# A change to a kernel

A Trainium2 kernel in raw Bass. Each change is traced through the code before it is run; then its result is given, and at the end why.

## The inputs

The reference program's inputs, by name, type and shape:

~~~text
L0_attn_x: float32 [2, 1024, 128]
L0_attn_wq: float32 [16, 64, 128]
L0_attn_wk: float32 [16, 64, 128]
L0_attn_wv: float32 [16, 64, 128]
L0_attn_wo: float32 [128, 1024]
L0_ffn_Wqkv: float32 [6, 128, 3072]
L0_ffn_q_scale: float32 [6, 64]
L0_ffn_k_scale: float32 [6, 64]
L0_ffn_Wo: float32 [6, 1024, 128]
L0_ffn_ln_g: float32 [6, 128]
L0_ffn_ln_b: float32 [6, 128]
L0_ffn_W1: float32 [6, 128, 682]
L0_ffn_b1: float32 [6, 682]
L0_ffn_W2: float32 [6, 341, 128]
L0_ffn_b2: float32 [6, 128]
L1_attn_norm_w: float32 [128]
L1_attn_Wq: float32 [128, 1024]
L1_attn_Wkv: float32 [128, 2048]
L1_attn_Wo: float32 [1024, 128]
L1_attn_q_gamma: float32 [16, 64]
L1_attn_k_gamma: float32 [16, 64]
L1_ffn_router_w: float32 [16, 128]
L1_ffn_bias: float32 [16]
L1_ffn_gate_w: float32 [16, 128, 128]
L1_ffn_up_w: float32 [16, 128, 128]
L1_ffn_down_w: float32 [16, 128, 128]
L1_ffn_sh_gate_w: float32 [128, 256]
L1_ffn_sh_up_w: float32 [128, 256]
L1_ffn_sh_down_w: float32 [256, 128]
~~~

## The kernel

This version passes the check below. Parts that the changes do not touch are left out, as marked.

~~~python
from contextlib import ExitStack
import numpy as np
import concourse.bass as bass
from concourse import mybir
from concourse.alu_op_type import AluOpType as ALU
F32 = mybir.dt.float32
F32R = mybir.dt.float32r
BF16 = mybir.dt.bfloat16
ACT = mybir.ActivationFunctionType
AX = mybir.AxisListType
P = 128
B, S, D = 2, 1024, 128
# ... lines 13 to 15 left out
PAIRS = H // 2
# ... lines 17 to 21 left out
CH = 512
NCH = N // CH
# ... lines 24 to 31 left out
BANK = 512
START = 4
# ... lines 34 to 39 left out
    def __init__(self, engine, sem, start=0):
        self.engine, self.sem, self.start, self.count = engine, sem, start, 0
# ... lines 42 to 45 left out
def start_semaphores(nc, stage, sems):
    with nc.sbuf_tensor(stage + "_scratch", [P, len(sems)], F32) as scratch, nc.Block() as block:
        @block.gpsimd
        def _(pool):
            for i, sem in enumerate(sems):
                nc.gpsimd.memset(scratch[:, i:i + 1], 0.0).then_inc(sem, START)
# ... lines 52 to 57 left out
def tensors(ctx, nc, prefix):
    def sb(name, shape, dt=F32):
        return ctx.enter_context(nc.sbuf_tensor(prefix + name, shape, dt))
    def ps(name, shape, dt=F32):
        return ctx.enter_context(nc.psum_tensor(prefix + name, shape, dt))
    def sem(name):
        return ctx.enter_context(nc.semaphore(prefix + name))
    return sb, ps, sem
def norm_statistics(nc, dve, link, x, stats, mv, count):
    for t in range(count):
        last = nc.vector.bn_stats(stats[:, t, :], x[:, t, :])
    link(last)
    for t in range(count):
        last = nc.vector.bn_aggr(mv[:, t, :], stats[:, t, :])
    link(last)
def load_and_norm(nc, m, d):
    HT = NT // 2
    with ExitStack() as ctx:
        sb, ps, sem = tensors(ctx, nc, "n0_")
# ... lines 77 to 84 left out
        x_first, x_second, ident_in, const_in, ready, dchain, veps_ready, rstd_ready, xn_ready, xnT_ps = map(sem, (
            "x_first", "x_second", "ident_in", "const_in", "ready", "dchain", "veps_ready", "rstd_ready", "xn_ready",
            "xnT_ps"))
        xT_ready, zeros = sem("xT_ready"), sem("zeros")
        block = ctx.enter_context(nc.Block())
        @block.sync
        def _(sp):
            tokens = d["x"].rearrange("(t p) d -> p t d", p=P)
            sp.dma_start(m.x[:, 0:HT, :], tokens[:, 0:HT, :]).then_inc(x_first, 16)
            sp.dma_start(m.x[:, HT:NT, :], tokens[:, HT:NT, :]).then_inc(x_second, 16)
# ... lines 95 to 116 left out
        def _(dve):
            chain = Chain(dve, dchain)
            def statistics(h):
                half = slice(h * HT, (h + 1) * HT)
                norm_statistics(nc, dve, chain.link, m.x[:, half, :], stats[:, half, :], mv[:, half, :], HT)
                nc.vector.tensor_scalar(veps[:, half], mv[:, half, 1], LN_EPS, None, ALU.add).then_inc(veps_ready, 1)
# ... lines 123 to 126 left out
            for t in range(NT):
                if t % HT == 0:
                    dve.wait_ge(rstd_ready, t // HT + 1)
                nc.vector.tensor_scalar(xn[:, t, :], m.x[:, t, :], mv[:, t, 0:1], rstd[:, t:t + 1],
                                        ALU.subtract, ALU.mult).then_inc(xn_ready, 1)
# ... lines 132 to 152 left out
def causal_attention(nc, m, d):
    TB = S // P
    UNITS = B * TB
# ... lines 156 to 167 left out
    with ExitStack() as ctx:
        sb, ps, sem = tensors(ctx, nc, "a0_")
        wa, wb, wo = m.a_wa, m.a_wb, m.a_wo
# ... lines 171 to 175 left out
        OT = sb("OT", [P, CH])
# ... lines 177 to 187 left out
        psO = ps("psO", [P, BANK])
# ... lines 189 to 191 left out
        (s_ps, max_done, least_done, diff_done, exp_done, factor_done, sum_done, scale_done,
         norm_done, t_ps, ev_act, ev_dve, pv_ps, ot_ready, pm_ps, pm_out, zeroed, cleared,
         rot_done) = sems = [sem(name) for name in names]
        wa_in, wb_in, wo_in = m.wa_in, m.wb_in, m.wo_in
        start_semaphores(nc, "a0", sems + [wa_in, wb_in, wo_in])
        W = H * DH
# ... lines 198 to 201 left out
        def use(g, i):
            return START + 6 + g * UNITS + i
# ... lines 204 to 210 left out
        def _(sp):
# ... lines 212 to 216 left out
            for g in range(0, PAIRS):
# ... lines 218 to 220 left out
                sp.dma_start(wo[:, :], d["a_wo"][bass.ds(g, 1)].rearrange("g f d -> (g f) d")).then_inc(wo_in, 16)
# ... lines 222 to 227 left out
        def _(pe):
# ... lines 229 to 245 left out
            def transposes(g, i, r):
                qi, o = i % TB, group(i, r)
                if r % 2 == 0:
                    pe.wait_ge(norm_done, START + g * NCK + chunk(i, r // 2) + 1)
                who = owner[(o - 2) % NG]
                pe.wait_ge(ev_act if who == "a" else ev_dve, START + g * owner.count(who) + by(who, o - 1) - by(who, -TAIL))
                js = range(2 * r, min(2 * r + 2, qi + 1))
                for x, (e, j) in enumerate((e, j) for e in range(2) for j in js):
                    last = nc.tensor.transpose(psT[:, o % 2, x * P:(x + 1) * P], prob[:, i % 4, e, j * P:(j + 1) * P],
                                               m.ident[:, :])
                last.then_inc(t_ps, 1)
            def values(g, k, kts):
# ... lines 258 to 261 left out
                if kts[0] == 0:
                    pe.wait_ge(ot_ready, START + 4 * g + k + 1)
# ... lines 264 to 270 left out
            def project(n, w, b, x, c):
# ... lines 272 to 275 left out
                else:
                    for j in range(4):
                        tokens = slice(b * S + c * CH + j * P, b * S + c * CH + (j + 1) * P)
                        last = nc.tensor.matmul(psM[:, j * P:(j + 1) * P], m.xnT[:, tokens], w[:, 2, :], start=True, stop=True)
                    last.then_inc(pm_ps, 1)
            def project_out(n, g, k):
                pe.wait_ge(pm_out, n)
                pe.wait_ge(ot_ready, START + 4 * g + k + 2)
                nc.tensor.matmul(psM[:, :], wo[:, :], OT[:, :], start=True, stop=True).then_inc(pm_ps, 1)
# ... lines 285 to 289 left out
            pe.wait_ge(cleared, START + 2)
# ... lines 291 to 336 left out
        def _(act):
# ... lines 338 to 357 left out
            def factors(g, i):
                act.wait_ge(diff_done, START + g * LARGE + large(i) + 1)
                nc.scalar.activation(factor[:, i % 2, :, :], diff[:, i % 2, :, :], ACT.Exp).then_inc(factor_done, 1)
            def heads_out(g, k):
                act.wait_ge(pv_ps, START + 4 * g + k + 2)
                act.wait_ge(pm_ps, use(g, 4 * (k + 1)) + 1)
                nc.scalar.activation(OT[:, :], psO[:, :], ACT.Copy).then_inc(ot_ready, 1)
# ... lines 365 to 405 left out
            nc.scalar.activation(OT[:, :], psO[:, :], ACT.Copy).then_inc(ot_ready, 1)
        @block.gpsimd
        def _(pool):
            def normalise(g, i, c):
                n = width(i, c)
                pool.wait_ge(scale_done, START + g * UNITS + i + 1)
                nc.gpsimd.tensor_tensor(prob[:, i % 4, :, c * CH:c * CH + n], prob[:, i % 4, :, c * CH:c * CH + n],
                                        spread(scale[:, i % 2, c, :], 2, n), ALU.mult).then_inc(norm_done, 1)
# ... lines 414 to 426 left out
            nc.gpsimd.tensor_tensor(m.rot[:, :, :, :], m.rot_base[:, :, :, :], spread(m.rot_scale[:, :, :], 1, S // P),
                                    ALU.mult).then_inc(rot_done, 1)
# ... lines 429 to 433 left out
        def _(dve):
# ... lines 435 to 438 left out
            def add_out(n, k):
                dve.wait_ge(pm_ps, n + 1)
                cols = slice(k % 4 * CH, (k % 4 + 1) * CH)
                v.tensor_tensor(m.branchT[:, cols], m.branchT[:, cols], psM[:, :], ALU.add).then_inc(pm_out, 1)
# ... lines 443 to 454 left out
            def scales(g, i):
                dve.wait_ge(exp_done, START + g * 2 * NCK + 2 * chunk(i + 1))
                dve.wait_ge(norm_done, START + g * NCK + chunk(i - 1))
                if chunks_of[i] == 1:
                    v.reciprocal(scale[:, i % 2, 0, :], rsum[:, i % 2, 0, :]).then_inc(scale_done, 1)
                    return
                u = START + g * 3 * LARGE + 3 * large(i)
                dve.wait_ge(factor_done, START + g * LARGE + large(i) + 1)
# ... lines 463 to 465 left out
                v.tensor_tensor(total[:, i % 2, :], parts[:, i % 2, 0, :], parts[:, i % 2, 1, :], ALU.add).then_inc(sum_done, 1)
                dve.wait_ge(sum_done, u + 2)
                v.reciprocal(rinv[:, i % 2, :], total[:, i % 2, :]).then_inc(sum_done, 1)
# ... lines 469 to 475 left out
            v.memset(V[:, TB:NT, :], 0.0).then_inc(cleared, 1)
            v.memset(OT[:, :], 0.0).then_inc(cleared, 1)
# ... lines 478 to 502 left out
class Turns:
# ... lines 504 to 511 left out
        last = [(n, name) for n in range(4, 20) for name in self.WITH_FFN[n % 4]
                if n < 15 or n == 15 and name[0] not in "kq" or n > 15 and name[0] in "FBGUY"]
# ... lines 514 to 527 left out
    def bank(self, region, n, name):
        return self.regions[region].index((n, name)) % 2
# ... lines 530 to 538 left out
def windowed_layers(nc, m, d):
    W = H * DH
# ... lines 541 to 543 left out
    with ExitStack() as ctx:
        sb, ps, sem = tensors(ctx, nc, "b_")
        w_raw = sb("w_raw", [P, 3 * W])
        w_hi, w_lo, xs_hi, xs_lo = m.w_hi, m.w_lo, m.xs_hi, m.xs_lo
        wo = sb("wo", [P, PAIRS, D])
# ... lines 549 to 567 left out
        OT = m.xnT[:, W:2 * W].rearrange("p (h t) -> p h t", t=P)
# ... lines 569 to 585 left out
        (x_in, wo_in, ffn_in, scale_in, v_ps, k_ps, q_ps, sq_done, rot_done, ss_done,
         khat_done, v_ready, win_even, win_odd, tr_ps, tr_act, tr_dve, s_ps, max_done, sub_done, exp_done, sums_done, sum_done,
         o_ps, norm_done, halo_done, pchain, fxT_ready, fstat_done, frstd_done, fshift_done, fx_ready, table_done,
         fchain) = sems = [sem(name) for name in names]
        win_in = (win_even, win_odd)
        raw_in, w_upper, w_split, xs_upper, xs_ready = early = (m.raw_in, m.w_upper, m.w_split, m.xs_upper, m.xs_ready)
        start_semaphores(nc, "b", sems + list(early))
# ... lines 593 to 603 left out
        def _(sp):
            def load_raw(layer):
                sp.dma_start(w_raw[:, :], d["b_wqkv"][bass.ds(layer, 1)].rearrange("l d f -> (l d) f")).then_inc(raw_in, 16)
            def load_wo(layer):
                sp.dma_start(wo[:, :, :], d["b_wo"][bass.ds(layer, 1)].rearrange("l p h d -> (l p) h d")).then_inc(wo_in, 16)
# ... lines 609 to 641 left out
            sp.wait_ge(ss_done, START + 2 * LAYERS * NT)
# ... lines 643 to 651 left out
        def _(pe):
# ... lines 653 to 782 left out
            def heads(region, layer, n, g):
                pe.wait_ge(norm_done, tile(layer, n) + 1)
                transpose4(take(region, layer, n, f"o{g}"), lambda j: o[:, 4 * g + j, :, :].rearrange("p e f -> p (e f)"))
            def project_out(region, layer, n):
                dst = take(region, layer, n, "w")
                pe.wait_ge(tr_act, turns.number(region, layer, n, "o1", "act"))
                if n % NT == 0:
                    pe.wait_ge(wo_in, START + 16 * layer + n // NT * 16 + 16)
                for hp in range(PAIRS):
                    mm = nc.tensor.matmul(dst[:, 0:P], wo[:, hp, :], OT[:, hp, :], start=hp == 0, stop=hp == PAIRS - 1)
                mm.then_inc(tr_ps, 1)
# ... lines 794 to 809 left out
        def _(act):
# ... lines 811 to 817 left out
            def square(layer, n, what):
                x = "kq".index(what)
                act.wait_ge((k_ps, q_ps)[x], tile(layer, n) + 1)
                act.wait_ge(ss_done, START + 2 * (tile(layer, n) - START) + x - 1)
# ... lines 822 to 875 left out
            def slot(region, layer, n, project_next=True, scores_next=True, ffn=True, attend=True, shifted=True):
                f = n % 4 if ffn else None
                split = n == 13 and region == "body"
# ... lines 879 to 941 left out
        def _(dve):
# ... lines 943 to 946 left out
            def rotate(layer, n, what, part):
# ... lines 948 to 962 left out
                else:
                    nc.vector.tensor_tensor(t2[:, x, :].rearrange("p (h c f) -> p h c f", c=2, f=DH // 2),
                                            src[:, :, ::-1, :], sin, ALU.mult).then_inc(rot_done, 1)
            def norms(layer, n, what):
# ... lines 967 to 969 left out
                nc.vector.tensor_reduce(ss[:, x, :], sq[:, x, :].rearrange("p (h f) -> p h f", f=DH), AX.X, ALU.add)\
                    .then_inc(ss_done, 1)
# ... lines 972 to 982 left out
            def row_sums(layer, n):
# ... lines 984 to 987 left out
                nc.vector.reciprocal(rr[:, :], rs[:, :]).then_inc(sum_done, 1)
            def weighted(region, layer, n):
                dve.wait_ge(sum_done, tile(layer, n) + 1)
                dve.wait_ge(o_ps, tile(layer, n) + 3)
                nc.vector.tensor_tensor(o[:, :, :, :].rearrange("p h e f -> p e h f"),
                                        psD[:, :].rearrange("p (e h f) -> p e h f", e=2, f=DH),
                                        spread(rr[:, :].rearrange("p (e h) -> p e h", e=2), 3, DH),
                                        ALU.mult).then_inc(norm_done, 1)
            def residual(region, layer, n):
# ... lines 997 to 999 left out
                bank = 1 if entering else turns.bank(region, n, "w")
# ... lines 1001 to 1003 left out
            def ffn_statistics(region, layer, n):
# ... lines 1005 to 1016 left out
                nc.vector.tensor_tensor(veps[:, :], veps[:, :], mv[:, :, 1], ALU.add).then_inc(fstat_done, 1)
            def ffn_offsets(layer, n):
                dve.wait_ge(frstd_done, chunk(layer, n // 4 - 1) + 1)
                nc.vector.scalar_tensor_tensor(out=shift[:, :], in0=mv[:, :, 0], scalar=-1.0, in1=rstd[:, :],
                                               op0=ALU.mult, op1=ALU.mult).then_inc(fshift_done, 1)
            def gated(region, layer, n, i):
# ... lines 1023 to 1025 left out
                nc.vector.scalar_tensor_tensor(out=hid[0:width, i, :], in0=psC[0:width, turns.bank(region, n, f"U{i}"), :],
                                               scalar=cols[0:width, 3 + i:4 + i], in1=hid[0:width, i, :],
                                               op0=ALU.add, op1=ALU.mult).then_inc(tr_dve, 1)
            def ffn_out(region, layer, n):
# ... lines 1030 to 1033 left out
                nc.vector.scalar_tensor_tensor(out=m.xa[:, a:a + CH], in0=psC[:, turns.bank(region, n, "Y"), :], scalar=b2,
                                               in1=m.xb[:, a:a + CH], op0=ALU.add, op1=ALU.add).then_inc(tr_dve, 1)
            def slot(region, layer, n, project_next=True, scores_next=True, ffn=True, attend=True):
                f = n % 4 if ffn else None
                split = n == 13 and region == "body"
# ... lines 1039 to 1089 left out
        def _(pool):
            def chain(layer, n):
                return START + 4 + 6 * (tile(layer, n) - START + 1)
            def add(layer, n, what):
                x = "kq".index(what)
                pool.wait_ge(rot_done, START + 2 * (tile(layer, n) - START) + x + 1)
                nc.gpsimd.tensor_tensor(t1[:, x, :], t1[:, x, :], t2[:, x, :], ALU.add).then_inc(pchain, 1)
            def clamp(layer, n, what):
                x = "kq".index(what)
                pool.wait_ge(ss_done, START + 2 * (tile(layer, n) - START) + x + 1)
# ... lines 1100 to 1105 left out
            def normed(layer, n, what, count):
                x, u = "kq".index(what), n % 2
                pool.wait_ge(pchain, count)
                nc.gpsimd.tensor_tensor(hat[:, u, 1 - x, :].rearrange("p (hp e f) -> p e hp f", e=2, f=DH),
                                        t1[:, x, :].rearrange("p (e hp f) -> p e hp f", e=2, f=DH),
                                        spread(rn[:, x, :].rearrange("p (e hp) -> p e hp", e=2), 3, DH),
                                        ALU.mult).then_inc(khat_done, 1)
# ... lines 1113 to 1168 left out
def second_norm(nc, m, d):
    with ExitStack() as ctx:
        sb, ps, sem = tensors(ctx, nc, "n1_")
# ... lines 1172 to 1186 left out
        (in_, dchain, x_ps, stat_done, pow_done, offset_done, xn_ready, xr_ready, n_ps, n_ready, r_ps, r_ready, logits_ps,
         score_done) = map(sem, names)
# ... lines 1189 to 1236 left out
        def _(pool):
# ... lines 1238 to 1240 left out
            nc.gpsimd.tensor_tensor(offset[:, :], negative[:, :], scale[:, 0, :], ALU.mult).then_inc(offset_done, 1)
            nc.gpsimd.tensor_tensor(scale[:, 1, :], least[:, 1, :], m.minus_half[:, 0:NT], ALU.pow).then_inc(pow_done, 1)
        @block.vector
        def _(dve):
            chain = Chain(dve, dchain)
            v = nc.vector
            for c in range(NCH):
                first = c * CH + c * CH // S + 1
                v.tensor_tensor(m.branchT[:, c * CH:(c + 1) * CH], m.branchT[:, c * CH:(c + 1) * CH],
                                m.xa[:, first:first + CH], ALU.add).then_inc(dchain, 1)
            chain.count = NCH
            for c in range(NCH):
                dve.wait_ge(x_ps, T4 * (c + 1))
                tiles = slice(T4 * c, T4 * (c + 1))
                last = v.tensor_tensor(m.x[:, tiles, :], m.x[:, tiles, :],
                                       psX[:, c, :].rearrange("p (t f) -> p t f", f=D), ALU.add)
            chain.link(last)
            norm_statistics(nc, dve, chain.link, m.x, stats, mv, NT)
            v.tensor_scalar(negative[:, :], mv[:, :, 0], -1.0, None, ALU.mult).then_inc(stat_done, 1)
            chain.link(v.tensor_scalar(least[:, 0, :], mv[:, :, 1], LN_EPS, None, ALU.add))
            v.scalar_tensor_tensor(out=least[:, 1, :], in0=least[:, 0, :], scalar=RMS_EPS, in1=mv[:, :, 1],
                                   op0=ALU.mult, op1=ALU.add).then_inc(stat_done, 1)
            dve.wait_ge(pow_done, 2)
            for t in range(NT):
                v.tensor_scalar(xr[:, t, :], m.x[:, t, :], mv[:, t, 0:1], scale[:, 1, t:t + 1],
                                ALU.subtract, ALU.mult).then_inc(xr_ready, 1)
# ... lines 1267 to 1269 left out
def routing(nc, m, dve, chain, part):
# ... lines 1271 to 1283 left out
    def ranks(n):
        beats = above[:, 0:NT * n * n].rearrange("p (t i j) -> p t i j", i=n, j=n)
        chain.link(v.tensor_reduce(rank[:, 0:NT * n].rearrange("p (t i) -> p t i", i=n), beats, AX.X, ALU.add))
    if part == "groups":
        chain.link(v.tensor_tensor(s[:, :, :], score[:, :, :], spread(bias[:, :], 1, NT), ALU.add))
# ... lines 1289 to 1295 left out
        chain.link(v.tensor_tensor(gscore[:, :, :].rearrange("p t g -> p (t g)"), top[:, :], second[:, :], ALU.add))
# ... lines 1297 to 1300 left out
        chain.link(v.tensor_scalar(gout[:, :, :], gsel[:, :, :], -1.0, None, ALU.add))
        by_group = masked[:, :, :].rearrange("p t (g c) -> p (t g) c", g=GROUPS)
        flat = gsel[:, :, :].rearrange("p t g -> p (t g)"), gout[:, :, :].rearrange("p t g -> p (t g)")
        chain.link(v.tensor_tensor(by_group, s[:, :, :].rearrange("p t (g c) -> p (t g) c", g=GROUPS),
                                   spread(flat[0], 2, E // GROUPS), ALU.mult))
        chain.link(v.tensor_tensor(by_group, by_group, spread(flat[1], 2, E // GROUPS), ALU.add))
    elif part == "compared":
        compare(masked[:, :, :], E)
    elif part == "ranks":
        ranks(E)
    else:
        chain.link(v.tensor_scalar(masked[:, :, :], rank[:, :].rearrange("p (t i) -> p t i", i=E), float(TOP_K),
                                   None, ALU.is_lt))
        chain.link(v.tensor_tensor(masked[:, :, :], masked[:, :, :], score[:, :, :], ALU.mult))
        chain.link(v.tensor_reduce(wsum[:, :], masked[:, :, :], AX.X, ALU.add))
        chain.link(v.tensor_scalar(wsum[:, :], wsum[:, :], 1e-20, None, ALU.add))
        chain.link(v.reciprocal(wsum[:, :], wsum[:, :]))
        chain.link(v.tensor_scalar(wsum[:, :], wsum[:, :], ROUTE_SCALE, None, ALU.mult))
        v.tensor_tensor(m.combine[:, 0:E, :].rearrange("p e t -> p t e"), masked[:, :, :],
                        spread(wsum[:, :], 2, E), ALU.mult)
        v.memset(m.combine[:, E:NE, :], 1.0)
def capped_attention(nc, m, d):
    TB = S // P
    QW = S // 2
# ... lines 1325 to 1327 left out
    UNITS = 4
    USES, FIRST = 14, 10
    with ExitStack() as ctx:
        sb, ps, sem = tensors(ctx, nc, "c_")
        gamma, w, wo = m.c_gamma, m.c_w, m.c_wo
        factor = sb("factor", [P, PAIRS + 1, 2])
        fac = sb("fac", [P, 2])
        qk = sb("qk", [P, NT, 2 * P])
        V = sb("V", [P, NT, P])
        sq = sb("sq", [P, 4, 2 * P])
        hat = sb("hat", [P, 2, 4, 2 * P])
        ss = sb("ss", [P, 2, 4, 4])
        rn = sb("rn", [P, 2, 4, 4])
        Q_hi = sb("Q_hi", [P, N], F32R)
        Q_lo = sb("Q_lo", [P, N], F32R)
        K_hi = sb("K_hi", [P, N], F32R)
        K_lo = sb("K_lo", [P, N], F32R)
# ... lines 1345 to 1360 stand in the diff
        def use(g, i, u):
            return START + FIRST + g * B * USES + i // HALF * USES + u
        def unit(g, v):
            return START + g * UNITS + v
        @block.sync
        def _(sp):
            for u, done in enumerate((m.e_in_even, m.e_in_odd)):
# ... lines 1368 to 1374 stand in the diff
                    .then_inc(w_in, 16)
            sp.wait_ge(g_in, START + 16)
            sp.wait_ge(w_in, START + (PAIRS + 1) * 16)
            sp.wait_ge(wo_in, START + (PAIRS + 1) * 16)
        @block.tensor
        def _(pe):
            def scores(g, i):
# ... lines 1382 to 1388 stand in the diff
                    keys = slice(b * S + (2 * kp + k) * P, b * S + (2 * kp + k + 1) * P)
                    queries = slice(b * S + qh * QW, b * S + (qh + 1) * QW)
                    for x, (keys_part, queries_part) in enumerate(((K_hi, Q_hi), (K_lo, Q_hi), (K_hi, Q_lo))):
                        for e in range(2):
                            h = slice(64 * e, 64 * e + 64)
                            last = nc.tensor.matmul(psS[:, k, e, :], keys_part[h, keys], queries_part[h, queries],
                                                    start=x == 0, stop=x == 2)
                last.then_inc(s_ps, 1)
            def values(g, i):
                b, kp = i // HALF, i % KP
                pe.wait_ge(exp_done, START + g * SLOTS + i + 1)
                if kp == 0:
                    pe.wait_ge(heads_done, unit(g, i // KP))
                for k in range(2):
                    for e in range(2):
                        last = nc.tensor.matmul(psO[64 * e:64 * e + 64, :], V[:, b * TB + 2 * kp + k, 64 * e:64 * e + 64],
# ... lines 1405 to 1407 left out
            def bank(n):
                pe.wait_ge(pp_out, n - 1)
            def queries_keys(n, u, b, t2):
                bank(n)
                for j in range(2):
                    t = b * TB + 2 * t2 + j
                    last = nc.tensor.matmul(psP[:, u % 2, j * 2 * P:(j + 1) * 2 * P], m.xrT[:, t * P:(t + 1) * P],
                                            w[:, 0:2 * P], start=True, stop=True)
                last.then_inc(pp_ps, 1)
            def values_in(n, u, b, i):
                bank(n)
                for j in range(4):
                    t = b * TB + 4 * i + j
                    last = nc.tensor.matmul(psP[:, u % 2, j * P:(j + 1) * P], m.xrT[:, t * P:(t + 1) * P],
                                            w[:, 2 * P:3 * P], start=True, stop=True)
                last.then_inc(pp_ps, 1)
            def transposes(n, u, groups, i, x):
                bank(n)
                pe.wait_ge(hat_done, groups)
                for t in range(4):
# ... lines 1428 to 1451 stand in the diff
            for i in range(2):
                values_in(START + 4 + i, i, 0, i)
            for j, x in enumerate((1, 0)):
                transposes(START + 6 + j, j, START + 1, 0, x)
            pe.wait_ge(pp_out, START + 8)
            scores(0, 0)
            for j, x in enumerate((1, 0)):
                transposes(START + 8 + j, j, START + 2, 1, x)
            for g in range(0, PAIRS):
                for i in range(SLOTS):
                    half, p = i // HALF, i % HALF
                    b = 1 - half
                    groups = START + 2 + g * 4 + 2 * half
                    scores(g, i + 1)
                    if p == 0:
                        if half == 1:
# ... lines 1468 to 1501 stand in the diff
                act.wait_ge(pp_ps, START + t2 + 1)
                nc.scalar.activation(qk[:, 2 * t2:2 * t2 + 2, :], psP[:, t2 % 2, :].rearrange("p (t f) -> p t f", f=2 * P),
                                     ACT.Copy).then_inc(pp_out, 1)
            for i in range(2):
                act.wait_ge(pp_ps, START + 5 + i)
                nc.scalar.activation(V[:, 4 * i:4 * i + 4, :], psP[:, i, :].rearrange("p (t f) -> p t f", f=P), ACT.Copy)\
                    .then_inc(pp_out, 1)
            for g in range(0, PAIRS):
                for i in range(SLOTS):
                    act.wait_ge(s_ps, START + g * SLOTS + i + 1)
                    act.wait_ge(pv_ps, START + g * SLOTS + i - 1)
                    act.wait_ge(pair_done, START + g * SLOTS + i - 1)
# ... lines 1514 to 1519 left out
        def _(pool):
            def squares(landed, b, i, groups):
                pool.wait_ge(pp_out, landed)
                tiles = slice(b * TB + 4 * i, b * TB + 4 * i + 4)
                pool.wait_ge(red_done, groups)
                nc.gpsimd.tensor_tensor(sq[:, :, :], qk[:, tiles, :], qk[:, tiles, :], ALU.mult).then_inc(sq_done, 1)
            def norms(i, groups):
                pool.wait_ge(ss_done, groups + 1)
                nc.gpsimd.tensor_tensor(rn[:, i, :, :], ss[:, i, :, :],
                                        m.minus_half[:, 0:16].rearrange("p (t h) -> p t h", h=4), ALU.pow)\
                    .then_inc(rn_done, 1)
            def normed(b, i, groups, read):
                tiles = slice(b * TB + 4 * i, b * TB + 4 * i + 4)
                pool.wait_ge(rn_done, groups + 1)
                pool.wait_ge(pp_ps, read)
# ... lines 1535 to 1544 stand in the diff
                pool.wait_ge(sum_done, adds - 1)
# ... lines 1546 to 1552 stand in the diff
                normed(0, i, START + i, START)
            pool.wait_ge(cleared, START + 2)
            for g in range(0, PAIRS):
                for half in range(B):
                    b = 1 - half
                    i = half * HALF
# ... lines 1559 to 1577 stand in the diff
            def queries_keys(n, u, b, t2):
                dve.wait_ge(pp_ps, n + 1)
                t = b * TB + 2 * t2
                v.tensor_copy(qk[:, t:t + 2, :], psP[:, u % 2, :].rearrange("p (t f) -> p t f", f=2 * P))\
                    .then_inc(pp_out, 1)
            def values_in(n, u, b, i):
                dve.wait_ge(pp_ps, n + 1)
                t = b * TB + 4 * i
                v.tensor_copy(V[:, t:t + 4, :], psP[:, u % 2, :].rearrange("p (t f) -> p t f", f=P)).then_inc(pp_out, 1)
            def heads_out(n, u, b, i, x):
                dve.wait_ge(pp_ps, n + 1)
                cols = slice(b * S + i * CH, b * S + (i + 1) * CH)
                v.tensor_scalar((Q_hi, K_hi)[x][:, cols], psP[:, u % 2, :], fac[:, x:x + 1], None, ALU.mult)\
                    .then_inc(upper_done, 1)
                uppers[0] += 1
                dve.wait_ge(upper_done, START + uppers[0])
                v.scalar_tensor_tensor(out=(Q_lo, K_lo)[x][:, cols], in0=psP[:, u % 2, :], scalar=fac[:, x:x + 1],
                                       in1=(Q_hi, K_hi)[x][:, cols], op0=ALU.mult, op1=ALU.subtract).then_inc(pp_out, 1)
            uppers = [0]
            def norms(i, groups):
                dve.wait_ge(sq_done, groups + 1)
                dve.wait_ge(rn_done, groups - 1)
                v.tensor_reduce(ss[:, i, :, :], sq[:, :, :].rearrange("p t (h f) -> p t h f", f=DH), AX.X, ALU.add)\
                    .then_inc(red_done, 1)
                dve.wait_ge(red_done, groups + 1)
# ... lines 1603 to 1610 stand in the diff
                if kp == 0:
                    out = acc[:, i // KP % 2, :, :]
                else:
# ... lines 1614 to 1628 stand in the diff
            v.tensor_copy(fac[:, :], factor[:, 0, :]).then_inc(factor_done, 1)
            chain = Chain(dve, rchain, START)
            norms(0, START)
            dve.wait_ge(m.bias_in, 16)
            routing(nc, m, dve, chain, "groups")
            norms(1, START + 1)
            dve.wait_ge(factor_done, START + 2)
            dve.wait_ge(pp_out, START + 6)
            for i in range(2):
                for j, x in enumerate((1, 0)):
                    heads_out(START + 6 + 2 * i + j, j, 0, i, x)
            routing(nc, m, dve, chain, "compared")
            for g in range(0, PAIRS):
                for half in range(B):
                    b = 1 - half
                    i = half * HALF
                    groups = START + 2 + g * 4 + 2 * half
                    if half == 1:
                        dve.wait_ge(pp_out, use(g, i, 0))
                        v.tensor_copy(fac[:, :], factor[:, bass.ds(g + 1, 1), :].rearrange("p g x -> p (g x)"))\
                            .then_inc(factor_done, 1)
                    queries_keys(use(g, i, 0), 0, b, 0)
# ... lines 1651 to 1686 stand in the diff
        x_hi = sb("x_hi", [D, N], F32R)
        x_lo = sb("x_lo", [D, N], F32R)
        w_gu, w_down = m.e_w_gu, m.e_w_down
        w_hi = sb("w_hi", [D, 2, 2, F], F32R)
        w_lo = sb("w_lo", [D, 2, 2, F], F32R)
        weight = sb("weight", [P, 2, NT])
        sg = sb("sg", [F, 2, CH])
        hT = sb("hT", [F, 2, CH])
        psG = ps("psG", [P, 2, BANK])
        psU = ps("psU", [P, 2, BANK])
        psY = ps("psY", [P, 2, BANK])
        names = "x_upper x_split w_upper w_split gu_ps silu_done h_done y_ps y_done weight_done out_done".split()
        (x_upper, x_split, w_upper, w_split, gu_ps, silu_done, h_done, y_ps, y_done, weight_done,
         out_done) = sems = [sem(name) for name in names]
        w_in = (m.e_in_even, m.e_in_odd)
        start_semaphores(nc, "e", sems + list(w_in))
# ... lines 1703 to 1722 left out
        def _(pe):
            def gate_up(i, c):
# ... lines 1725 to 1731 left out
                for x, dst in enumerate((psG, psU)):
                    tokens = slice((c % NCH) * CH, (c % NCH + 1) * CH)
                    last = split_product(nc, dst[:, c % 2, :], w_hi[:, u, x, :], w_lo[:, u, x, :],
                                         x_hi[:, tokens], x_lo[:, tokens])
# ... lines 1736 to 1750 left out
        def _(act):
# ... lines 1752 to 1765 left out
            for c in range(NCH):
                tokens = slice(c * CH, (c + 1) * CH)
                nc.scalar.activation(x_hi[:, tokens], m.xnT[:, tokens], ACT.Copy).then_inc(x_upper, 1)
# ... lines 1769 to 1781 left out
        def _(dve):
            v = nc.vector
            def add(i, c):
                dve.wait_ge(y_ps, START + PER * i + c + 1)
                for t in range(4):
                    tile = (c % NCH) * 4 + t
                    last = v.scalar_tensor_tensor(out=m.x[:, tile, :], in0=psY[:, c % 2, t * P:(t + 1) * P],
                                                  scalar=weight[:, c // NCH, tile:tile + 1], in1=m.x[:, tile, :],
                                                  op0=ALU.mult, op1=ALU.add)
                last.then_inc(y_done, 1)
            for c in range(NCH):
                tokens = slice(c * CH, (c + 1) * CH)
                dve.wait_ge(x_upper, START + c + 1)
                v.tensor_tensor(x_lo[:, tokens], m.xnT[:, tokens], x_hi[:, tokens], ALU.subtract).then_inc(x_split, 1)
            for i in range(0, NE // 2):
# ... lines 1797 to 1801 left out
                for c in range(PER):
# ... lines 1803 to 1805 left out
                    v.tensor_tensor(hT[:, c % 2, :], psU[:, c % 2, :], sg[:, c % 2, :], ALU.mult).then_inc(h_done, 1)
# ... lines 1807 to 1810 left out
    sb, _, _ = tensors(ctx, nc, "")
# ... lines 1812 to 1821 left out
    m.ones = sb("ones", [P, P])
# ... lines 1823 to 1839 left out
    half = np.arange(0, DH, 2, dtype=np.float32)
# ... lines 1841 to 1893 left out
def first_weights(ctx, nc, m):
    sb, _, sem = tensors(ctx, nc, "a0_")
    m.a_wa = sb("wa", [P, 3, P])
    m.a_wb = sb("wb", [P, 3, P])
    m.a_wo = sb("wo", [P, D])
    m.wa_in, m.wb_in, m.wo_in, m.rot_in = map(sem, ("wa_in", "wb_in", "wo_in", "rot_in"))
def local_weights(ctx, nc, m):
    sb, _, sem = tensors(ctx, nc, "b_")
# ... lines 1902 to 1905 left out
    m.raw_in, m.w_upper, m.w_split, m.xs_upper, m.xs_ready = map(sem, ("raw_in", "w_upper", "w_split", "xs_upper", "xs_ready"))
def routing_memory(ctx, nc, m):
    sb, _, sem = tensors(ctx, nc, "r_")
# ... lines 1909 to 1922 left out
    m.bias_in = sem("bias_in")
def capped_weights(ctx, nc, m):
    sb, _, sem = tensors(ctx, nc, "c_")
    m.c_gamma = sb("gamma", [P, PAIRS + 1, 2])
    m.c_w = sb("w", [P, 3 * P])
    m.c_wo = sb("wo", [P, D])
    m.g_in, m.w_in, m.c_wo_in = map(sem, ("g_in", "w_in", "wo_in"))
    sb, _, sem = tensors(ctx, nc, "e_")
    m.e_w_gu = sb("w_gu", [D, 2, 2, F])
    m.e_w_down = sb("w_down", [F, 2, D])
    m.e_in_even, m.e_in_odd = sem("w_in_even"), sem("w_in_odd")
# ... lines 1934 to 1961 left out
~~~

## The check

Each version is built for the chip and then run in the instruction-level simulator with its race detector on. The run must end, and the outputs must be finite and agree with the reference within bounds. A version can fail by a data race, a semaphore race, a deadlock, NaN or inf, wrong values, a read of memory that it has not written, or a refusal by the build. The simulator fills memory that was never written with NaN and refuses most reads of bytes that still belong to an earlier tile.

## Change 1, to the kernel above

~~~diff
--- before.py
+++ after.py
@@ -1345,16 +1345,16 @@
         prob = sb("prob", [P, 2, 2, 2, QW])
         pairs = sb("pairs", [P, 2, 2, QW])
         acc = sb("acc", [P, 2, 2, QW])
-        heads = sb("heads", [P, QW])
-        rec = sb("rec", [P, QW])
-        OT = sb("OT", [P, QW])
+        OT = sb("OT", [P, 2, QW])
+        rec = sb("rec", [P, 2, 8])
         psS = ps("psS", [P, 2, 2, QW])
         psO = ps("psO", [P, QW])
         psP = ps("psP", [P, 2, BANK])
+        psK = ps("psK", [P, 2, 8])
         names = ("s_ps tanh_done exp_done pv_ps pair_done sum_done heads_done pp_ps pp_out sq_done "
-                 "red_done ss_done rn_done hat_done ot_ready upper_done factor_done cleared rchain").split()
+                 "red_done ss_done rn_done hat_done k_ps rec_done upper_done factor_done cleared rchain").split()
         (s_ps, tanh_done, exp_done, pv_ps, pair_done, sum_done, heads_done, pp_ps, pp_out, sq_done,
-         red_done, ss_done, rn_done, hat_done, ot_ready, upper_done, factor_done, cleared, rchain) = sems = [sem(name) for name in names]
+         red_done, ss_done, rn_done, hat_done, k_ps, rec_done, upper_done, factor_done, cleared, rchain) = sems = [sem(name) for name in names]
         g_in, w_in, wo_in = m.g_in, m.w_in, m.c_wo_in
         start_semaphores(nc, "c", sems + [g_in, w_in, wo_in])
         block = ctx.enter_context(nc.Block())
@@ -1368,7 +1368,7 @@
                 sp.dma_start(m.e_w_gu[:, u, :, :], d["e_gate_up"][u]).then_inc(done, 16)
                 sp.dma_start(m.e_w_down[:, u, :], d["e_down"][u]).then_inc(done, 16)
             for g in range(0, PAIRS):
-                sp.wait_ge(pp_ps, use(g, 0, 8))
+                sp.wait_ge(pp_ps, use(g, 0, 4))
                 sp.dma_start(wo[:, :], d["c_wo"][bass.ds(g, 1)].rearrange("g f d -> (g f) d")).then_inc(wo_in, 16)
                 sp.wait_ge(pp_ps, use(g, 0, 8))
                 sp.dma_start(w[:, :], d["c_wqkv"][bass.ds(g + 1, 1)].rearrange("g d x f -> (g d) (x f)"))\
@@ -1382,7 +1382,7 @@
                 b, qh, kp = i // HALF % B, i // KP % 2, i % KP
                 pe.wait_ge(tanh_done, START + g * SLOTS + i)
                 if i % HALF == 0:
-                    pe.wait_ge(pp_out, use(g, i, 0) - 3)
+                    pe.wait_ge(pp_out, use(g, i, 0) - 2)
                 elif i % HALF == 2:
                     pe.wait_ge(pp_out, use(g, i, 0) - 1)
                 for k in range(2):
@@ -1428,24 +1428,27 @@
                     last = nc.tensor.transpose(psP[:, u % 2, t * P:(t + 1) * P], hat[:, i, t, x * P:(x + 1) * P],
                                                m.ident[:, :])
                 last.then_inc(pp_ps, 1)
-            def key_sums(n, u, g, v):
-                bank(n)
+            def key_sums(g, v):
                 pe.wait_ge(sum_done, START + (KP - 1) * (g * UNITS + v))
+                pe.wait_ge(rec_done, unit(g, v) - 1)
                 if (g, v) == (0, 0):
                     pe.wait_ge(cleared, START + 2)
                 for e in range(2):
-                    last = nc.tensor.matmul(psP[64 * e:64 * e + 64, u % 2, :], m.ones[:, 0:64], acc[:, (v + 1) % 2, e, :],
-                                            start=True, stop=True)
-                last.then_inc(pp_ps, 1)
+                    for t in range(4):
+                        last = nc.tensor.matmul(psK[:, (v + 1) % 2, 4 * e + t:4 * e + t + 1],
+                                                acc[:, (v + 1) % 2, e, t * P:(t + 1) * P], m.ones[:, 0:1], start=True, stop=True)
+                last.then_inc(k_ps, 1)
             def project_out(n, u, g, v):
-                bank(n)
-                pe.wait_ge(ot_ready, unit(g, v) + 1)
+                bank(n + 1)
+                pe.wait_ge(heads_done, unit(g, v))
                 if v < 2:
                     pe.wait_ge(wo_in, START + (g + 1 + v) * 16)
                 for t in range(4):
-                    last = nc.tensor.matmul(psP[:, u % 2, t * P:(t + 1) * P], OT[:, t * P:(t + 1) * P], wo[:, :],
-                                            start=True, stop=True)
-                last.then_inc(pp_ps, 1)
+                    for e in range(2):
+                        h = slice(64 * e, 64 * e + 64)
+                        last = nc.tensor.matmul(psP[:, (u + e) % 2, t * P:(t + 1) * P], OT[h, (v + 1) % 2, t * P:(t + 1) * P],
+                                                wo[h, :], start=True, stop=True)
+                last.then_inc(pp_ps, 2)
             pe.wait_ge(w_in, START + 16)
             for t2 in range(4):
                 queries_keys(START + t2, t2, 0, t2)
@@ -1468,34 +1471,32 @@
                             pe.wait_ge(w_in, START + (g + 2) * 16)
                         queries_keys(use(g, i, 0), 0, b, 0)
                     elif p == 1:
-                        key_sums(use(g, i, 2), 2, g, 2 * half)
+                        key_sums(g, 2 * half)
+                        project_out(use(g, i, 2), 2, g, 2 * half)
                     elif p == 2:
-                        queries_keys(use(g, i, 4), 4, b, 3)
+                        queries_keys(use(g, i, 5), 5, b, 3)
                     elif p == 3:
-                        values_in(use(g, i, 6), 6, b, 1)
+                        values_in(use(g, i, 7), 7, b, 1)
                     elif p == 4:
                         transposes(use(g, i, 8), 8, groups + 1, 0, 1)
                     elif p == 5:
-                        key_sums(use(g, i, 9), 9, g, 2 * half + 1)
+                        key_sums(g, 2 * half + 1)
+                        project_out(use(g, i, 9), 9, g, 2 * half + 1)
                     elif p == 6:
-                        transposes(use(g, i, 11), 11, groups + 2, 1, 1)
+                        transposes(use(g, i, 12), 12, groups + 2, 1, 1)
                     elif p == 7:
-                        transposes(use(g, i, 12), 12, groups + 2, 1, 0)
+                        transposes(use(g, i, 13), 13, groups + 2, 1, 0)
                     values(g, i)
                     if p == 0:
                         queries_keys(use(g, i, 1), 1, b, 1)
                     elif p == 1:
-                        queries_keys(use(g, i, 3), 3, b, 2)
+                        queries_keys(use(g, i, 4), 4, b, 2)
                     elif p == 2:
-                        values_in(use(g, i, 5), 5, b, 0)
-                    elif p == 3:
-                        project_out(use(g, i, 7), 7, g, 2 * half)
+                        values_in(use(g, i, 6), 6, b, 0)
                     elif p == 5:
-                        transposes(use(g, i, 10), 10, groups + 1, 0, 0)
-                    elif p == 7:
-                        project_out(use(g, i, 13), 13, g, 2 * half + 1)
-            key_sums(use(PAIRS, 0, 0), 0, PAIRS, 0)
-            project_out(use(PAIRS, 0, 1), 1, PAIRS, 0)
+                        transposes(use(g, i, 11), 11, groups + 1, 0, 0)
+            key_sums(PAIRS, 0)
+            project_out(use(PAIRS, 0, 0), 0, PAIRS, 0)
         @block.scalar
         def _(act):
             for t2 in range(4):
@@ -1535,10 +1536,6 @@
                 nc.gpsimd.tensor_tensor(hat[:, i, :, :].rearrange("p t (h f) -> p t h f", f=DH),
                                         qk[:, tiles, :].rearrange("p t (h f) -> p t h f", f=DH),
                                         spread(rn[:, i, :, :], 3, DH), ALU.mult).then_inc(hat_done, 1)
-            def divide(reciprocal, projected):
-                pool.wait_ge(pp_out, reciprocal + 1)
-                pool.wait_ge(pp_ps, projected)
-                nc.gpsimd.tensor_tensor(OT[:, :], heads[:, :], rec[:, :], ALU.mult).then_inc(ot_ready, 1)
             def add_keys(g, i):
                 pool.wait_ge(pair_done, START + g * SLOTS + i + 1)
                 adds = START + (KP - 1) * (g * UNITS + i // KP) + i % KP
@@ -1546,7 +1543,7 @@
                 a = acc[:, i // KP % 2, :, :]
                 nc.gpsimd.tensor_tensor(a, a, pairs[:, i % 2, :, :], ALU.add).then_inc(sum_done, 1)
             nc.gpsimd.memset(acc[:, 1, :, :], 1.0).then_inc(cleared, 1)
-            nc.gpsimd.memset(heads[:, :], 0.0).then_inc(cleared, 1)
+            nc.gpsimd.memset(OT[:, 1, :], 0.0).then_inc(cleared, 1)
             for i in range(2):
                 squares(START + 2 * i + 2, 0, i, START + i)
                 norms(i, START + i)
@@ -1559,19 +1556,16 @@
                     groups = START + 2 + g * 4 + 2 * half
                     squares(use(g, i, 2), b, 0, groups)
                     norms(0, groups)
-                    divide(use(g, i, 2), use(g, i, 0) - 1)
                     add_keys(g, i + 1)
-                    normed(b, 0, groups, use(g, i, 0) - 1)
-                    squares(use(g, i, 5), b, 1, groups + 1)
+                    normed(b, 0, groups, use(g, i, 0))
+                    squares(use(g, i, 6), b, 1, groups + 1)
                     add_keys(g, i + 2)
                     norms(1, groups + 1)
                     add_keys(g, i + 3)
-                    normed(b, 1, groups + 1, use(g, i, 0) - 1)
+                    normed(b, 1, groups + 1, use(g, i, 0))
                     add_keys(g, i + 5)
-                    divide(use(g, i, 9), use(g, i, 8))
                     add_keys(g, i + 6)
                     add_keys(g, i + 7)
-            divide(use(PAIRS, 0, 0), use(PAIRS, 0, 0) - 1)
         @block.vector
         def _(dve):
             v = nc.vector
@@ -1603,8 +1597,7 @@
                 v.tensor_scalar(ss[:, i, :, :], ss[:, i, :, :], 1e-24, None, ALU.max).then_inc(ss_done, 1)
             def unit_out(g, n):
                 dve.wait_ge(pv_ps, START + g * SLOTS + KP * (n + 1))
-                dve.wait_ge(ot_ready, unit(g, n) + 1)
-                v.tensor_copy(heads[:, :], psO[:, :]).then_inc(heads_done, 1)
+                v.tensor_copy(OT[:, n % 2, :], psO[:, :]).then_inc(heads_done, 1)
             def add_pair(g, i):
                 dve.wait_ge(exp_done, START + g * SLOTS + i + 1)
                 kp, u = i % KP, START + (KP - 1) * (g * UNITS + i // KP)
@@ -1614,15 +1607,21 @@
                     out = pairs[:, i % 2, :, :]
                     dve.wait_ge(sum_done, u + 1 if kp == 3 else u)
                 v.tensor_tensor(out, prob[:, i % 2, 0, :, :], prob[:, i % 2, 1, :, :], ALU.add).then_inc(pair_done, 1)
-            def reciprocals(n, u, g, l):
-                dve.wait_ge(pp_ps, n + 1)
-                dve.wait_ge(ot_ready, unit(g, l))
-                v.reciprocal(rec[:, :], psP[:, u % 2, :]).then_inc(pp_out, 1)
-            def add_out(n, u, l):
-                dve.wait_ge(pp_ps, n + 1)
-                tiles = slice((l - 1) % UNITS * 4, (l - 1) % UNITS * 4 + 4)
-                v.tensor_tensor(m.x[:, tiles, :], m.x[:, tiles, :], psP[:, u % 2, :].rearrange("p (t f) -> p t f", f=D),
-                                ALU.add).then_inc(pp_out, 1)
+            def reciprocals(g, l):
+                dve.wait_ge(k_ps, unit(g, l) + 1)
+                v.reciprocal(rec[:, (l + 1) % 2, :], psK[:, (l + 1) % 2, :]).then_inc(rec_done, 1)
+            def add_out(n, u, g, l):
+                dve.wait_ge(pp_ps, n + 2)
+                dve.wait_ge(rec_done, unit(g, l) + 1)
+                for e in range(2):
+                    for t in range(4):
+                        tile = (l - 1) % UNITS * 4 + t
+                        last = v.scalar_tensor_tensor(out=m.x[:, tile, :], in0=psP[:, (u + e) % 2, t * P:(t + 1) * P],
+                                                      scalar=rec[:, (l + 1) % 2, 4 * e + t:4 * e + t + 1], in1=m.x[:, tile, :],
+                                                      op0=ALU.mult, op1=ALU.add)
+                    last.then_inc(pp_out, 1)
+                    if e == 0:
+                        dve.wait_ge(pp_out, n + 1)
             dve.wait_ge(g_in, START + 16)
             v.tensor_scalar(factor[:, :, :], gamma[:, :, :], 1.0, DH ** 0.5, ALU.add, ALU.mult).then_inc(factor_done, 1)
             dve.wait_ge(factor_done, START + 1)
@@ -1651,36 +1650,36 @@
                     add_pair(g, i)
                     queries_keys(use(g, i, 1), 1, b, 1)
                     norms(0, groups)
-                    reciprocals(use(g, i, 2), 2, g, 2 * half)
+                    reciprocals(g, 2 * half)
+                    add_out(use(g, i, 2), 2, g, 2 * half)
                     add_pair(g, i + 1)
                     if (g, half) == (0, 0):
                         routing(nc, m, dve, chain, "ranks")
-                    queries_keys(use(g, i, 3), 3, b, 2)
-                    queries_keys(use(g, i, 4), 4, b, 3)
+                    queries_keys(use(g, i, 4), 4, b, 2)
+                    queries_keys(use(g, i, 5), 5, b, 3)
                     add_pair(g, i + 2)
-                    values_in(use(g, i, 5), 5, b, 0)
-                    values_in(use(g, i, 6), 6, b, 1)
+                    values_in(use(g, i, 6), 6, b, 0)
+                    values_in(use(g, i, 7), 7, b, 1)
                     norms(1, groups + 1)
                     add_pair(g, i + 3)
                     unit_out(g, 2 * half)
-                    add_out(use(g, i, 7), 7, 2 * half)
                     if half == 1:
                         dve.wait_ge(factor_done, START + g + 3)
                     heads_out(use(g, i, 8), 8, b, 0, 1)
                     add_pair(g, i + 4)
                     if (g, half) == (0, 0):
                         routing(nc, m, dve, chain, "weights")
-                    reciprocals(use(g, i, 9), 9, g, 2 * half + 1)
+                    reciprocals(g, 2 * half + 1)
+                    add_out(use(g, i, 9), 9, g, 2 * half + 1)
                     add_pair(g, i + 5)
-                    heads_out(use(g, i, 10), 10, b, 0, 0)
-                    heads_out(use(g, i, 11), 11, b, 1, 1)
+                    heads_out(use(g, i, 11), 11, b, 0, 0)
+                    heads_out(use(g, i, 12), 12, b, 1, 1)
                     add_pair(g, i + 6)
-                    heads_out(use(g, i, 12), 12, b, 1, 0)
+                    heads_out(use(g, i, 13), 13, b, 1, 0)
                     add_pair(g, i + 7)
                     unit_out(g, 2 * half + 1)
-                    add_out(use(g, i, 13), 13, 2 * half + 1)
-            reciprocals(use(PAIRS, 0, 0), 0, PAIRS, 0)
-            add_out(use(PAIRS, 0, 1), 1, 0)
+            reciprocals(PAIRS, 0)
+            add_out(use(PAIRS, 0, 0), 0, PAIRS, 0)
 def experts(nc, m, d, out):
     with ExitStack() as ctx:
         sb, ps, sem = tensors(ctx, nc, "e_")
~~~

### Trace

1. Hunks in order.
- Tensors: `heads` goes; `OT` becomes [P,2,QW], `rec` [P,2,8], and PSUM `psK` [P,2,8] is new. `ot_ready` is replaced by `k_ps` and `rec_done`.
- SP: the `wo` load waits `pp_ps` at use 4, not 8.
- PE `scores`: -3 becomes -2.
- PE: `key_sums` writes `psK`; `project_out` writes both `psP` banks and adds 2 to `pp_ps`. Uses are renumbered.
- Pool: `divide` is removed, `OT[:,1]` is cleared, `squares` and `normed` counts move.
- DVE: `unit_out` writes `OT`, `reciprocals` reads `psK`, and `add_out` runs eight `scalar_tensor_tensor` instructions.

2. Space. `psS` takes 4 banks, `psO` 1, `psP` 2 and `psK` 64 bytes in bank 7: 8 of 8 banks. SBUF shrinks from 6144 to 4160 bytes for the three tensors.

3. Use numbering. A half makes uses 0, 1, 2+3, 4, 5, 6, 7, 8, 9+10, 11, 12, 13, which is 14 = `USES`. The prologue makes 4+2+4 = 10 = `FIRST`. Before `add_out(use 2)`, `pp_out` equals n; e=0 makes n+1, the inner wait asks n+1, and e=1 makes n+2. `queries_keys(4)` then asks n-1 = use 3, reached after e=0. The counts agree. The tail is `add_out(use(PAIRS,0,0))`, with `pp_ps` reaching n+2.

4. Do the `psP` banks collide? `project_out(2)` calls `bank(n + 1)`, so `pp_out` >= use 2: uses 0 and 1 are evacuated and both banks are free. Use 4 writes bank 0 while DVE may read bank 1 (e=1); use 5 asks use 4, after e=1. At u=9, e=0 is bank 1 and e=1 is bank 0; use 11 (bank 1) asks 10, after bank 1 was read; use 12 (bank 0) asks 11. Each writer is closed by its own `bank` line.

5. Row tiles. `OT[h,...]` and `wo[h,:]` start at partition 0 or 64, so e=0 and e=1 use different row tiles. The Trainium skill's PSUM page says different row tiles must not write one bank at the same time. Here e selects the bank through `(u + e) % 2`, so concurrent pairs differ in bank. Each matmul is a whole group, so clearing bits over the bank loses no partial sum. One increment on the last matmul covers all: the TensorE page states that matmuls finish in program order.

6. `psK` slots share a bank. `key_sums(U)` waits `rec_done` >= START+U-1, which covers reciprocal U-2. Can reciprocal U-1 still read the bank? For U=1 at p=5, PE has earlier passed `queries_keys(4)`, which needs `pp_out` = use 3. That increment comes from `add_out(2)`, behind `dve.wait_ge(rec_done, unit + 1)`. For U=2, PE has passed `transposes(11)`, needing use 10, behind reciprocal 1. The tail follows uses 11 to 13. The suspected collision is excluded through `pp_out`.

7. Arithmetic. `key_sums` takes lhsT [128 keys,128 queries] and rhs `m.ones[:, 0:1]`, giving query t*P+p in column 4e+t. `project_out` gives tokens on partitions, so `rec[..., 4e+t]` is that token's per-head reciprocal. Dividing after the per-head product and summing over e equals the old form. Dummy unit U=0: acc slot 1 is 1.0, `OT` slot 1 is 0, rec is 1/128, and zero is added. One PSUM input and a [P,1] scalar match the operand form in `experts`.

8. `OT` hazards. `unit_out(U)` writes slot U%2, last read by `project_out(U-1)`. DVE did `add_out(U-1)`, waiting `pp_ps` n+2, earlier. The RAW is `heads_done` >= START+U, meaning units up to U-1 are copied. The Pool clear is covered by `cleared` START+2 in `key_sums(0,0)`, ahead of `project_out` on PE; `unit_out(0,1)` follows `add_out(0,0)`.

9. `rec` and `acc`. `rec_done` reaches START+U+1, which `add_out` asks. `acc` slot U%2 is rewritten by pair kp=0 of unit U after `reciprocals(U-1)` waited on `k_ps`; that `key_sums` read exactly this slot. The removed `pp_ps` wait is thereby replaced. Between e=0 and e=1 both touch `m.x` tiles; the `pp_out` wait orders them, and tiles within one e are distinct.

10. `wo`. `pp_ps` = use(g,0,4) is reached only by the +2 of `project_out(g,0)`, the last reader of the old weights. `project_out(g,1)` asks START+(g+2)*16, the new load. `w` is reloaded at `pp_ps` use 8, and `values_in(7)` raises it exactly there.

11. `scores` first slot: K0 is use 8, Q0 use 11; -2 gives `pp_out` >= use 12, enough. At slot 2, K1 is use 12 and -1 gives 13. Q1 is now use 13, needed at slot 4, and no `scores` line asks for it. PE has passed `queries_keys(1)`, with `pp_out` >= next use 0, before `scores(4)` at p=3. In the prologue Q1 is use START+9 and that same line asks START+10. Closed.

12. `hat` and `qk`. `transposes(13)` is now last and reads hat slot 1; `normed(..., use(g,i,0))` waits for all 14. `squares(use 6)` has uses 4 and 5 landed. `fac` is rewritten only at `pp_out` use 0, after `heads_out(13)`.

13. Deadlock. DVE in `add_out(2)` needs PE p=1, which needs tanh of slots 0 and 1; slot 1 needs no pair of this half. `add_out(9)` precedes pair 5 and needs `scores(6)`, hence tanh of slot 5, which needs pairs 0 to 3: done. `key_sums(U=1)` needs add_keys 1 to 3, which Pool reaches after squares and norms that DVE has already served. PE p=7 `scores` needs use 11, whose transposes ran at p=5. No cycle appears. ACT's lines 1514 to 1519 are left out.

14. Forecast: every moved count resolves. The riskiest access is `key_sums` writing the `psK` bank while the previous reciprocal could still read it, closed by `bank(n)` on `pp_out` behind `add_out`'s `rec_done` wait. A pass is expected.

Verdict before the run: it passes the check (chance of passing: 88 in 100).

### Result

The version passed the check. It also gave the right result on a Trainium2 chip.

## Why change 1 passed

A near version failed with a data race:

~~~text
PsumBankConflict: PSUM bank conflict (core 0): PE WRITE(c_psP) and the earlier PE WRITE(c_psP) both use PSUM bank 5, partitions 0-31, and nothing orders them: the earlier instruction is PE instruction #21181 and engine PE is only synchronized with PE instructions through #21154. PSUM collision: two Tensor Engine matmuls from different row tiles (stationary operands at SBUF partitions 0 and 64, tiling mode 64x128) write the same PSUM bank quadrant (partitions 0-127 and 0-127) without ordering. The PE array runs different row tiles of one tiling mode concurrently; on trn2 this is NRT error 1004 (PSUM_COLLISION) at 4 or more fp32 columns per matmul and silently wrong sums at 1-2 columns.
[cut]
~~~

From that version to this one (the hunks that bear on the fault; 7 others are left out):

~~~diff
--- before.py
+++ after.py
@@ -1439,16 +1439,15 @@
                                                 acc[:, (v + 1) % 2, e, t * P:(t + 1) * P], m.ones[:, 0:1], start=True, stop=True)
                 last.then_inc(k_ps, 1)
-            def project_out(n, u, g, v, part):
-                bank(n)
+            def project_out(n, u, g, v):
+                bank(n + 1)
                 pe.wait_ge(heads_done, unit(g, v))
                 if v < 2:
                     pe.wait_ge(wo_in, START + (g + 1 + v) * 16)
-                for t in range(2):
-                    tokens = slice((2 * part + t) * P, (2 * part + t + 1) * P)
+                for t in range(4):
                     for e in range(2):
                         h = slice(64 * e, 64 * e + 64)
-                        last = nc.tensor.matmul(psP[:, u % 2, (2 * t + e) * P:(2 * t + e + 1) * P], OT[h, (v + 1) % 2, tokens],
+                        last = nc.tensor.matmul(psP[:, (u + e) % 2, t * P:(t + 1) * P], OT[h, (v + 1) % 2, t * P:(t + 1) * P],
                                                 wo[h, :], start=True, stop=True)
-                last.then_inc(pp_ps, 1)
+                last.then_inc(pp_ps, 2)
             pe.wait_ge(w_in, START + 16)
             for t2 in range(4):
@@ -1617,18 +1611,16 @@
                 dve.wait_ge(k_ps, unit(g, l) + 1)
                 v.reciprocal(rec[:, (l + 1) % 2, :], psK[:, (l + 1) % 2, :]).then_inc(rec_done, 1)
-            def add_out(n, u, g, l, part):
-                dve.wait_ge(pp_ps, n + 1)
+            def add_out(n, u, g, l):
+                dve.wait_ge(pp_ps, n + 2)
                 dve.wait_ge(rec_done, unit(g, l) + 1)
                 for e in range(2):
-                    for t in range(2):
-                        tile = (l - 1) % UNITS * 4 + 2 * part + t
-                        r = 4 * e + 2 * part + t
-                        last = v.scalar_tensor_tensor(out=m.x[:, tile, :], in0=psP[:, u % 2, (2 * t + e) * P:(2 * t + e + 1) * P],
-                                                      scalar=rec[:, (l + 1) % 2, r:r + 1], in1=m.x[:, tile, :],
+                    for t in range(4):
+                        tile = (l - 1) % UNITS * 4 + t
+                        last = v.scalar_tensor_tensor(out=m.x[:, tile, :], in0=psP[:, (u + e) % 2, t * P:(t + 1) * P],
+                                                      scalar=rec[:, (l + 1) % 2, 4 * e + t:4 * e + t + 1], in1=m.x[:, tile, :],
                                                       op0=ALU.mult, op1=ALU.add)
+                    last.then_inc(pp_out, 1)
                     if e == 0:
-                        last.then_inc(half_done, 1)
-                        dve.wait_ge(half_done, START + 2 * (unit(g, l) - START) + part + 1)
-                last.then_inc(pp_out, 1)
+                        dve.wait_ge(pp_out, n + 1)
             dve.wait_ge(g_in, START + 16)
             v.tensor_scalar(factor[:, :, :], gamma[:, :, :], 1.0, DH ** 0.5, ALU.add, ALU.mult).then_inc(factor_done, 1)
~~~

The most fragile place is `project_out`. Each head is now a 64-row matmul: `OT[h, ...]` and `wo[h, :]` start at SBUF partition 0 for e=0 and 64 for e=1, so the two heads sit in different row tiles. The message and the Trainium skill's PSUM page state the same rule: matmuls from different row tiles may not write one bank quadrant together, and queue order on the Tensor Engine does not prevent it.

The near version wrote both heads to `psP[:, u % 2, (2 * t + e) * P:...]`: disjoint columns, but one bank. `psS` fills banks 0 to 3 and `psO` bank 4, so bank 5 is `psP` slot 0. The message names partitions 0 and 64, mode 64x128 and PE #21181. The pair is likely the two `e` matmuls of a use with even `u`.

This version writes `psP[:, (u + e) % 2, ...]`, so within a call each bank is fed by one row tile. That takes both banks, so `bank(n + 1)` waits for `pp_out` >= n, with both evacuated. `add_out` releases them singly: the e=0 increment gives n+1, e=1 gives n+2. The next use asks n+1 and takes the e=0 bank; the one after asks n+2.

The trace in hindsight. The forecast was right. Step 5 decided it: row tiles at 0 and 64, with `(u + e) % 2` keeping them in different banks; step 4 supplied the evacuation order of both banks. Step 14 ranked the `psK` reuse as riskiest, whereas the near run shows the row-tile collision as the demonstrated danger; step 6's closure of `psK` still holds through `pp_out` and `rec_done`. Step 13 rested on left-out ACT lines and step 7 on the unprinted fill of `m.ones`; the passing run settles the deadlock and value doubts for this version, and the chip run gave the right result.

To carry over. When a matmul is split into 64-row halves at partitions 0 and 64, check that the two halves never write the same PSUM bank quadrant unordered, even at disjoint columns. If each half gets its own bank, recount the waits so that each bank is evacuated before it is written; here `bank(n + 1)` waits for both, and `add_out` releases them one at a time.
